# Giving the probability ring, the value accumulators and the output buffers an initial semaphore credit, and moving two bias-row loads onto the output-store semaphores

A Trainium2 kernel in raw Bass, reviewed for correctness before it was run.

## The reference

~~~python
import numpy as np
import jax
import jax.numpy as jnp
def _softmax(x, axis=-1):
    return jax.nn.softmax(x, axis=axis)
def _gelu(x):
    return jax.nn.gelu(x, approximate=True)
def _silu(x):
    return jax.nn.silu(x)
def _sigmoid(x):
    return jax.nn.sigmoid(x)
def _layernorm(x, axis=-1, eps=1e-05):
    m = jnp.mean(x, axis=axis, keepdims=True)
    v = jnp.var(x, axis=axis, keepdims=True)
    return (x - m) / jnp.sqrt(v + eps)
def _scatter_add(tgt, idx, src, axis=0):
    return tgt.at[idx].add(src)
def _segment_sum(src, seg, n):
    return jax.ops.segment_sum(src, seg, n)
kernel_name = 'mk_seq_preln_d1_jaxref_r8_21dd88'
def setup_inputs(seed: int=0):
    np.random.seed(seed)
    _w = jnp.asarray
    def _L0_attn_setup():
        import jax, jax.numpy as jnp
        import numpy as np
        import math
        D_MODEL, N_HEADS, D_K, D_C, D_HR = (128, 8, 128, 32, 32)
        B, S = (4, 256)
        key = jax.random.key(seed)
        ks = jax.random.split(key, 17)
        def lin(k, fan_in, fan_out):
            lim = 1.0 / math.sqrt(fan_in)
            kw, kb = jax.random.split(k)
            W = jax.random.uniform(kw, (fan_in, fan_out), jnp.float32, -lim, lim)
            b = jax.random.uniform(kb, (fan_out,), jnp.float32, -lim, lim)
            return (W, b)
        W_DQ, b_DQ = lin(ks[0], D_MODEL, D_C)
        W_UQ, b_UQ = lin(ks[1], D_C, N_HEADS * D_K)
        W_DKV, b_DKV = lin(ks[2], D_MODEL, D_C)
        W_UK, b_UK = lin(ks[3], D_C, N_HEADS * D_K)
        W_UV, b_UV = lin(ks[4], D_C, N_HEADS * D_K)
        W_QR, b_QR = lin(ks[5], D_C, N_HEADS * D_HR)
        W_KR, b_KR = lin(ks[6], D_MODEL, D_HR)
        W_O, b_O = lin(ks[7], N_HEADS * D_K, D_MODEL)
        h_t = jax.random.normal(ks[8], (B, S, D_MODEL), jnp.float32)
        return {'h_t': h_t, 'W_DQ': W_DQ, 'b_DQ': b_DQ, 'W_UQ': W_UQ, 'b_UQ': b_UQ, 'W_DKV': W_DKV, 'b_DKV': b_DKV, 'W_UK': W_UK, 'b_UK': b_UK, 'W_UV': W_UV, 'b_UV': b_UV, 'W_QR': W_QR, 'b_QR': b_QR, 'W_KR': W_KR, 'b_KR': b_KR, 'W_O': W_O, 'b_O': b_O}
    _L0_attn_in = _L0_attn_setup()
    def _L0_ffn_setup():
        import jax, jax.numpy as jnp
        import numpy as np
        BLOCK = 16
        _GRID = jnp.array([0.0, 0.5, 1.0, 1.5, 2.0, 3.0, 4.0, 6.0], dtype=jnp.float32)
        _MID = jnp.array([0.25, 0.75, 1.25, 1.75, 2.5, 3.5, 5.0], dtype=jnp.float32)
        def fp4_quant_dequant(x):
            shape = x.shape
            xb = x.reshape(shape[:-1] + (shape[-1] // BLOCK, BLOCK))
            scale = jnp.max(jnp.abs(xb), axis=-1, keepdims=True) / 6.0
            scale = jnp.maximum(scale, jnp.float32(1e-12))
            xn = xb / scale
            idx = jnp.searchsorted(_MID, jnp.abs(xn))
            q = _GRID[idx] * jnp.sign(xn) * scale
            return q.reshape(shape)
        def fp4_linear(x, w):
            xq = fp4_quant_dequant(x)
            wq = fp4_quant_dequant(w)
            return jnp.einsum('bsk,nk->bsn', xq, wq)
        key = jax.random.key(seed)
        k1, k2, k3, k4 = jax.random.split(key, 4)
        H, I = (128, 352)
        x = jax.random.normal(k1, (4, 512, H), dtype=jnp.float32)
        w_gate = jax.random.normal(k2, (I, H), dtype=jnp.float32) * 0.02
        w_up = jax.random.normal(k3, (I, H), dtype=jnp.float32) * 0.02
        w_down = jax.random.normal(k4, (H, I), dtype=jnp.float32) * 0.02
        return {'x': x, 'w_gate': w_gate, 'w_up': w_up, 'w_down': w_down}
    _L0_ffn_in = _L0_ffn_setup()
    _d = {'L0_attn_h_t': _L0_attn_in['h_t'], 'L0_attn_W_DQ': _L0_attn_in['W_DQ'], 'L0_attn_b_DQ': _L0_attn_in['b_DQ'], 'L0_attn_W_UQ': _L0_attn_in['W_UQ'], 'L0_attn_b_UQ': _L0_attn_in['b_UQ'], 'L0_attn_W_DKV': _L0_attn_in['W_DKV'], 'L0_attn_b_DKV': _L0_attn_in['b_DKV'], 'L0_attn_W_UK': _L0_attn_in['W_UK'], 'L0_attn_b_UK': _L0_attn_in['b_UK'], 'L0_attn_W_UV': _L0_attn_in['W_UV'], 'L0_attn_b_UV': _L0_attn_in['b_UV'], 'L0_attn_W_QR': _L0_attn_in['W_QR'], 'L0_attn_b_QR': _L0_attn_in['b_QR'], 'L0_attn_W_KR': _L0_attn_in['W_KR'], 'L0_attn_b_KR': _L0_attn_in['b_KR'], 'L0_attn_W_O': _L0_attn_in['W_O'], 'L0_attn_b_O': _L0_attn_in['b_O'], 'L0_ffn_w_gate': _L0_ffn_in['w_gate'], 'L0_ffn_w_up': _L0_ffn_in['w_up'], 'L0_ffn_w_down': _L0_ffn_in['w_down']}
    _x0 = _d['L0_attn_h_t']
    _d['L0_attn_h_t'] = jax.random.normal(jax.random.fold_in(jax.random.key(seed), 1), (8, 1024, 128), dtype=_x0.dtype)
    del _x0
    return _d
def reference(L0_attn_h_t, L0_attn_W_DQ, L0_attn_b_DQ, L0_attn_W_UQ, L0_attn_b_UQ, L0_attn_W_DKV, L0_attn_b_DKV, L0_attn_W_UK, L0_attn_b_UK, L0_attn_W_UV, L0_attn_b_UV, L0_attn_W_QR, L0_attn_b_QR, L0_attn_W_KR, L0_attn_b_KR, L0_attn_W_O, L0_attn_b_O, L0_ffn_w_gate, L0_ffn_w_up, L0_ffn_w_down):
    def _L0_attn_ref(h_t, W_DQ, b_DQ, W_UQ, b_UQ, W_DKV, b_DKV, W_UK, b_UK, W_UV, b_UV, W_QR, b_QR, W_KR, b_KR, W_O, b_O):
        import jax, jax.numpy as jnp
        import numpy as np
        import math
        D_MODEL, N_HEADS, D_K, D_C, D_HR = (128, 8, 128, 32, 32)
        B, S = (4, 256)
        b, s, _ = h_t.shape
        c_q = h_t @ W_DQ + b_DQ
        c_kv = h_t @ W_DKV + b_DKV
        q_c = (c_q @ W_UQ + b_UQ).reshape(b, s, N_HEADS, D_K).transpose(0, 2, 1, 3)
        k_c = (c_kv @ W_UK + b_UK).reshape(b, s, N_HEADS, D_K).transpose(0, 2, 1, 3)
        v_c = (c_kv @ W_UV + b_UV).reshape(b, s, N_HEADS, D_K).transpose(0, 2, 1, 3)
        q_r = (c_q @ W_QR + b_QR).reshape(b, s, N_HEADS, D_HR).transpose(0, 2, 1, 3)
        k_r = (h_t @ W_KR + b_KR)[:, None, :, :]
        k_r = jnp.broadcast_to(k_r, (b, N_HEADS, s, D_HR))
        q = jnp.concatenate([q_c, q_r], axis=-1)
        k = jnp.concatenate([k_c, k_r], axis=-1)
        scale = 1.0 / math.sqrt(D_K + D_HR)
        scores = jnp.einsum('bhsd,bhtd->bhst', q, k) * scale
        attn = jax.nn.softmax(scores, axis=-1)
        o = jnp.einsum('bhst,bhtd->bhsd', attn, v_c)
        o = o.transpose(0, 2, 1, 3).reshape(b, s, N_HEADS * D_K)
        return o @ W_O + b_O
    def _L0_ffn_ref(x, w_gate, w_up, w_down):
        import jax, jax.numpy as jnp
        import numpy as np
        BLOCK = 16
        _GRID = jnp.array([0.0, 0.5, 1.0, 1.5, 2.0, 3.0, 4.0, 6.0], dtype=jnp.float32)
        _MID = jnp.array([0.25, 0.75, 1.25, 1.75, 2.5, 3.5, 5.0], dtype=jnp.float32)
        def fp4_quant_dequant(x):
            shape = x.shape
            xb = x.reshape(shape[:-1] + (shape[-1] // BLOCK, BLOCK))
            scale = jnp.max(jnp.abs(xb), axis=-1, keepdims=True) / 6.0
            scale = jnp.maximum(scale, jnp.float32(1e-12))
            xn = xb / scale
            idx = jnp.searchsorted(_MID, jnp.abs(xn))
            q = _GRID[idx] * jnp.sign(xn) * scale
            return q.reshape(shape)
        def fp4_linear(x, w):
            xq = fp4_quant_dequant(x)
            wq = fp4_quant_dequant(w)
            return jnp.einsum('bsk,nk->bsn', xq, wq)
        gate = fp4_linear(x, w_gate)
        y = fp4_linear(x, w_up)
        h = jax.nn.silu(gate) * y
        return fp4_linear(h, w_down)
    x = L0_attn_h_t
    x = x + _L0_attn_ref(_layernorm(x, axis=-1), L0_attn_W_DQ, L0_attn_b_DQ, L0_attn_W_UQ, L0_attn_b_UQ, L0_attn_W_DKV, L0_attn_b_DKV, L0_attn_W_UK, L0_attn_b_UK, L0_attn_W_UV, L0_attn_b_UV, L0_attn_W_QR, L0_attn_b_QR, L0_attn_W_KR, L0_attn_b_KR, L0_attn_W_O, L0_attn_b_O)
    x = x + _L0_ffn_ref(_layernorm(x, axis=-1), L0_ffn_w_gate, L0_ffn_w_up, L0_ffn_w_down)
    return x
_drawn_inputs = setup_inputs
def setup_inputs(seed=0):
    import zlib
    import numpy as np
    out = dict(_drawn_inputs(seed))
    spreads = {}
    factors = {'L0_attn_W_DQ': 8.0,
     'L0_attn_b_DQ': 8.0,
     'L0_attn_W_UQ': 8.0,
     'L0_attn_b_UQ': 8.0,
     'L0_attn_W_DKV': 8.0,
     'L0_attn_b_DKV': 4.212,
     'L0_attn_W_UK': 8.0,
     'L0_attn_b_UK': 8.0,
     'L0_attn_W_UV': 3.285,
     'L0_attn_W_QR': 8.0,
     'L0_attn_b_QR': 8.0,
     'L0_attn_W_KR': 8.0,
     'L0_attn_b_KR': 8.0,
     'L0_attn_b_O': 2.979,
     'L0_ffn_w_gate': 5.741,
     'L0_ffn_w_up': 5.637,
     'L0_ffn_w_down': 5.66}
    for name, (base, spread) in spreads.items():
        noise = np.random.default_rng([zlib.crc32(name.encode()), seed]).standard_normal(out[name].shape)
        drawn = base * np.exp(spread * noise) if base else spread * noise
        out[name] = jnp.asarray(drawn.astype(out[name].dtype))
    for name, factor in factors.items():
        out[name] = (out[name] * factor).astype(out[name].dtype)
    return out
~~~

## The kernel before

This version passed the check below.

~~~python
from contextlib import ExitStack
import concourse.bass as bass
from concourse import mybir
F32 = mybir.dt.float32
F32R = mybir.dt.float32r
BF16 = mybir.dt.bfloat16
F16 = mybir.dt.float16
U32 = mybir.dt.uint32
ALU = mybir.AluOpType
ACT = mybir.ActivationFunctionType
AX = mybir.AxisListType
P = 128
LN_EPS = 1e-5
FP4_BLOCK = 16
FP4_MAX = 6.0
FP4_MIN_SCALE = 1e-12
EXPONENT_BITS = 0x7F800000
ROUND_HALF = 1.5 * 2.0 ** 22
TIES_DOWN = 1.0 - 2.0 ** -24
class Chain:
    def __init__(self, sem, per_pass):
        self.sem, self.per_pass = sem, per_pass
    def begin(self, eng, index):
        self.eng, self.base, self.n = eng, index * self.per_pass, 0
    def link(self, ins):
        self.n += 1
        ins.then_inc(self.sem, 1)
        self.eng.wait_ge(self.sem, self.base + self.n)
    def end(self):
        assert self.n == self.per_pass, (self.n, self.per_pass)
def mla_fp4_ffn_kernel(nc, x, W_DQ, b_DQ, W_UQ, b_UQ, W_DKV, b_DKV, W_UK, b_UK, W_UV, b_UV,
                       W_QR, b_QR, W_KR, b_KR, W_O, b_O, w_gate, w_up, w_down, out):
    B, S, D = x.shape
    DC = W_DQ.shape[1]
    DR = W_KR.shape[1]
    H = W_QR.shape[1] // DR
    DK = W_UQ.shape[1] // H
    I = w_gate.shape[0]
    LAT = DC + DR
    NT = S // P
    HALF = 512
    NSTEP = 2 * NT
    CW = 3 * DC + 1
    SCALE = float(DK + DR) ** -0.5
    NRING = 4
    LAG = 3
    IK = [(k, min(P, I - k)) for k in range(0, I, P)]
    NB_X, NB_H = D // FP4_BLOCK, I // FP4_BLOCK
    assert 2 * LAT == P and D == P and DK == P and NT * P == S
    with ExitStack() as ctx:
        def sb(name, shape, dt=F32):
            return ctx.enter_context(nc.sbuf_tensor(name, shape, dt))
        def bank(name):
            return ctx.enter_context(nc.psum_tensor(name, [P, HALF], F32))
        def sem(name):
            return ctx.enter_context(nc.semaphore(name))
        scores_ps = [bank(f"scores_ps{i}") for i in range(2)]
        rowmax_ps = [bank(f"rowmax_ps{i}") for i in range(2)]
        values_ps = [bank(f"values_ps{i}") for i in range(2)]
        miscA, miscB = bank("miscA"), bank("miscB")
        misc = [miscA, miscB]
        ident = sb("ident", [P, P])
        ones_row = sb("ones_row", [1, P])
        minus_half = sb("minus_half", [P, NT])
        wd = sb("wd", [P, 2 * LAT])
        wdq = sb("wdq", [P, DC])
        bias_k = sb("bias_k", [P, 1])
        bias_q = sb("bias_q", [DC, 1])
        wuq = sb("wuq", [DC + 1, H * DK])
        wuk = sb("wuk", [DC, H * DK])
        wuv = sb("wuv", [DC + 1, H * DK])
        wqr = sb("wqr", [DC + 1, H * DR])
        wo = sb("wo", [P, H, D])
        bo_row = sb("bo_row", [1, D])
        bdkv_row = sb("bdkv_row", [1, DC])
        wraw = sb("wraw", [P, 2 * len(IK), P])
        wdown_raw = sb("wdown_raw", [P, I])
        head_t = sb("head_t", [P, 2, 3 * (DC + 1)])
        absorb = sb("absorb", [DC + 1, H, 2 * LAT])
        wvo = sb("wvo", [P, H * DC // P, D])
        bias_row = sb("bias_row", [1, D])
        bias_c = sb("bias_c", [P, DC])
        wq_x = sb("wq_x", [P, 2 * len(IK), P])
        wq_down = sb("wq_down", [P, I])
        wgu_t = sb("wgu_t", [P, 2, I])
        wdown_t = sb("wdown_t", [P, len(IK), D])
        x_in = sb("x_in", [P, NT, D])
        x_keep = sb("x_keep", [P, NT, D])
        stats = sb("stats", [P, NT, 6])
        mean = sb("mean", [P, NT])
        var_eps = sb("var_eps", [P, NT])
        rstd = sb("rstd", [P, NT])
        xn = sb("xn", [P, NT, D])
        xn_t = sb("xn_t", [P, S])
        k_hi2 = sb("k_hi2", [P, S], F32R)
        keys = sb("keys", [P, S], F32R)
        keys_one = sb("keys_one", [LAT + 2, S], F32R)
        cq = sb("cq", [DC + 1, S])
        c_full = sb("c_full", [P, NT, DC])
        c_rest = sb("c_rest", [P, NT, DC])
        cval = sb("cval", [P, NT, CW + 1], BF16)
        q_hi = [sb(f"q_hi{i}", [P, S], F32R) for i in range(2)]
        q_lo = [sb(f"q_lo{i}", [LAT + 2, S], F32R) for i in range(2)]
        tile_max = sb("tile_max", [P, NT, 2])
        row_max = sb("row_max", [P, NT])
        shift_hi = sb("shift_hi", [NT, P], F32R)
        shift_lo = sb("shift_lo", [NT, P], F32R)
        prob = sb("prob", [P, NRING, HALF])
        prob_lo = sb("prob_lo", [P, NRING, HALF], F16)
        prob_hi = prob[:, :, :].bitcast(BF16).rearrange("p r (n two) -> p r n two", two=2)[:, :, :, 1]
        ctx_sum = sb("ctx_sum", [P, 2, 4, DC])
        row_sum_inv = sb("row_sum_inv", [P, 2, 4])
        context = sb("context", [P, NT, H * DC])
        context_t = sb("context_t", [P, H * DC])
        x2 = sb("x2", [P, NT, D])
        stats2 = sb("stats2", [P, NT, 6])
        mean2 = sb("mean2", [P, NT])
        ln_tmp = sb("ln_tmp", [P, 5, NT])
        var_eps2 = sb("var_eps2", [P, NT])
        rstd2 = sb("rstd2", [P, NT])
        x2n = sb("x2n", [P, D])
        xq = sb("xq", [P, D])
        xq_t = sb("xq_t", [P, P])
        tanh_g = sb("tanh_g", [P, I])
        gated = sb("gated", [P, I])
        hidden = sb("hidden", [P, I])
        hq = sb("hq", [P, I])
        hq_t = sb("hq_t", [P, len(IK) * P])
        y = sb("y", [P, 2, D])
        blk_max = sb("blk_max", [P, NB_H])
        blk_scale = sb("blk_scale", [P, NB_H])
        blk_inv = sb("blk_inv", [P, NB_H])
        quant_a = sb("quant_a", [P, I])
        quant_b = sb("quant_b", [P, I])
        x_loaded, w_loaded = sem("x_loaded"), sem("w_loaded")
        out_stored = [sem(f"out_stored{i}") for i in range(2)]
        consts_ready, pool_step = sem("consts_ready"), sem("pool_step")
        setup_pe, setup_act = sem("setup_pe"), sem("setup_act")
        chain_s = Chain(sem("chain_s"), 9 * (2 * len(IK) + 1))
        weights_quantized = sem("weights_quantized")
        x_kept, var_ready, rstd_ready, xn_ready = sem("x_kept"), sem("var_ready"), sem("rstd_ready"), sem("xn_ready")
        xn_transposed, xn_t_ready = sem("xn_transposed"), sem("xn_t_ready")
        k_projected, k_hi_ready, k_lo_ready = sem("k_projected"), sem("k_hi_ready"), sem("k_lo_ready")
        cq_projected, cq_ready = sem("cq_projected"), sem("cq_ready")
        c_projected, c_ready = sem("c_projected"), sem("c_ready")
        chain_a = Chain(sem("chain_a"), 7)
        q_projected, q_hi_ready, q_lo_ready = sem("q_projected"), sem("q_hi_ready"), sem("q_lo_ready")
        probe_ready, probe_reduced = sem("probe_ready"), sem("probe_reduced")
        max_ready, max_transposed = sem("max_ready"), sem("max_transposed")
        shift_ready, shift_loaded = sem("shift_ready"), sem("shift_loaded")
        scores_ready, prob_ready, prob_lo_ready = sem("scores_ready"), sem("prob_ready"), sem("prob_lo_ready")
        prob_used = [sem(f"prob_used{i}") for i in range(NRING)]
        values_used = [sem(f"values_used{i}") for i in range(2)]
        chain_h = Chain(sem("chain_h"), 2)
        context_ready = sem("context_ready")
        ctx_transposed, ctx_t_ready = sem("ctx_transposed"), sem("ctx_t_ready")
        attn_out, x2_ready = sem("attn_out"), sem("x2_ready")
        var2_ready, rstd2_ready = sem("var2_ready"), sem("rstd2_ready")
        xq_ready, xq_transposed, xq_t_ready = sem("xq_ready"), sem("xq_transposed"), sem("xq_t_ready")
        gate_up, tanh_ready, hq_ready = sem("gate_up"), sem("tanh_ready"), sem("hq_ready")
        hq_transposed, hq_t_ready = sem("hq_transposed"), sem("hq_t_ready")
        down, y_ready = sem("down"), sem("y_ready")
        chain_x = Chain(sem("chain_x"), 3)
        chain_f = Chain(sem("chain_f"), 19)
        N_LOADS = 25
        def quantize(dve, chain, dst, src, n):
            rows = src.shape[0]
            nb = n // FP4_BLOCK
            bmax, scale, inv = blk_max[:rows, :nb], blk_scale[:rows, :nb], blk_inv[:rows, :nb]
            a, b = quant_a[:rows, :n], quant_b[:rows, :n]
            def blocks(t):
                return t.rearrange("p (n k) -> p n k", k=FP4_BLOCK)
            def spread(t):
                return t.unsqueeze(2).to_broadcast([rows, nb, FP4_BLOCK])
            chain.link(nc.vector.tensor_reduce(bmax, blocks(src), AX.X, ALU.max, apply_absolute_value=True))
            chain.link(nc.vector.tensor_scalar(scale, bmax, 1.0 / FP4_MAX, FP4_MIN_SCALE, ALU.mult, ALU.max))
            chain.link(nc.vector.reciprocal(inv, scale))
            chain.link(nc.vector.tensor_tensor(blocks(a), blocks(src), spread(inv), ALU.mult))
            chain.link(nc.vector.tensor_scalar(b.bitcast(U32), a.bitcast(U32), EXPONENT_BITS, None, ALU.bitwise_and))
            chain.link(nc.vector.tensor_scalar(b, b, 1.0, ROUND_HALF, ALU.max, ALU.mult))
            chain.link(nc.vector.scalar_tensor_tensor(out=a, in0=a, scalar=TIES_DOWN, in1=b, op0=ALU.mult, op1=ALU.add))
            chain.link(nc.vector.tensor_tensor(a, a, b, ALU.subtract))
            return nc.vector.tensor_tensor(blocks(dst), blocks(a), spread(scale), ALU.mult)
        def aggregate(chain, stats_, mean_, var_eps_):
            total, diff, squares, var, between = (ln_tmp[:, k, :] for k in range(5))
            nc.vector.tensor_tensor(total, stats_[:, :, 1], stats_[:, :, 4], ALU.add)
            nc.vector.tensor_tensor(diff, stats_[:, :, 1], stats_[:, :, 4], ALU.subtract)
            chain.link(nc.vector.tensor_tensor(squares, stats_[:, :, 2], stats_[:, :, 5], ALU.add))
            nc.vector.tensor_scalar(mean_[:, :], total, 0.5, None, ALU.mult)
            nc.vector.tensor_scalar(var, squares, 1.0 / D, LN_EPS, ALU.mult, ALU.add)
            chain.link(nc.vector.scalar_tensor_tensor(out=between, in0=diff, scalar=0.25, in1=diff,
                                                      op0=ALU.mult, op1=ALU.mult))
            return nc.vector.tensor_tensor(var_eps_[:, :], var, between, ALU.add)
        block = ctx.enter_context(nc.Block())
        @block.sync
        def _(sp):
            def load(dst, src):
                sp.dma_start(dst, src).then_inc(w_loaded, 16)
                count[0] += 1
            count = [0]
            sp.dma_start(x_in[:, :, :], x[0].rearrange("(j p) d -> p j d", p=P)).then_inc(x_loaded, 16)
            for r in range(2):
                load(wd[:, r * LAT:r * LAT + DC], W_DKV)
                load(wd[:, r * LAT + DC:(r + 1) * LAT], W_KR)
                load(bias_k[r * LAT:r * LAT + DC, :], b_DKV.rearrange("(p a) -> p a", a=1))
                load(bias_k[r * LAT + DC:(r + 1) * LAT, :], b_KR.rearrange("(p a) -> p a", a=1))
            load(wdq[:, :], W_DQ)
            load(bias_q[:, :], b_DQ.rearrange("(p a) -> p a", a=1))
            load(wuq[0:DC, :], W_UQ)
            load(wuq[DC:DC + 1, :], b_UQ.rearrange("(a n) -> a n", a=1))
            load(wuk[:, :], W_UK)
            load(wuv[0:DC, :], W_UV)
            load(wuv[DC:DC + 1, :], b_UV.rearrange("(a n) -> a n", a=1))
            load(wqr[0:DC, :], W_QR)
            load(wqr[DC:DC + 1, :], b_QR.rearrange("(a n) -> a n", a=1))
            load(wo[:, :, :], W_O.rearrange("(h p) n -> p h n", p=P))
            load(bo_row[:, :], b_O.rearrange("(a n) -> a n", a=1))
            load(bdkv_row[:, :], b_DKV.rearrange("(a n) -> a n", a=1))
            for g, w in enumerate((w_gate, w_up)):
                full = len(IK) - 1
                load(wraw[:, g * len(IK):g * len(IK) + full, :], w[0:full * P, :].rearrange("(t p) n -> p t n", p=P))
                load(wraw[0:IK[-1][1], g * len(IK) + full, :], w[full * P:I, :])
            load(wdown_raw[:, :], w_down)
            assert count[0] == N_LOADS, count
            def batch(b, last):
                for h in range(H):
                    n = b * H + h
                    sp.wait_ge(shift_ready, 2 * (n + 1))
                    sp.dma_start(q_lo[h % 2][LAT:LAT + 1, :].bitcast(F32).rearrange("a (j s) -> a j s", s=P), shift_hi[:, :].bitcast(F32))\
                      .then_inc(shift_loaded, 16)
                    sp.dma_start(q_lo[h % 2][LAT + 1:LAT + 2, :].bitcast(F32).rearrange("a (j s) -> a j s", s=P), shift_lo[:, :].bitcast(F32))\
                      .then_inc(shift_loaded, 16)
                    if h == 0 and not last:
                        sp.wait_ge(xn_ready, b + 1)
                        sp.wait_ge(x_kept, b + 1)
                        sp.dma_start(x_in[:, :, :], x[bass.ds(b + 1, 1), :, :].rearrange("a (j p) d -> p (a j) d", p=P))\
                          .then_inc(x_loaded, 16)
                for j in range(NT):
                    sp.wait_ge(y_ready, b * NT + j + 1)
                    sp.dma_start(out[bass.ds(b, 1), j * P:(j + 1) * P, :].rearrange("a p d -> (a p) d"), y[:, j % 2, :])\
                      .then_inc(out_stored[j % 2], 16)
            with sp.Fori(0, B - 1) as b:
                batch(b, False)
            batch(B - 1, True)
            for r in range(2):
                sp.wait_ge(out_stored[r], 16 * B * NT // 2)
        @block.gpsimd
        def _(pool):
            pool.memset(ident[:, :], 0.0).then_inc(pool_step, 1)
            pool.wait_ge(pool_step, 1)
            pool.affine_select(out=ident[:, :], in_=ident[:, :], compare_op=ALU.not_equal, fill=1.0, base=0,
                               pattern=[[-1, P]], channel_multiplier=1).then_inc(consts_ready, 1)
            with pool.Fori(0, B) as b:
                pool.wait_ge(var_ready, b + 1)
                pool.wait_ge(consts_ready, 6)
                pool.tensor_tensor(rstd[:, :], var_eps[:, :], minus_half[:, :], ALU.pow).then_inc(rstd_ready, 1)
                for h in range(H):
                    n = b * H + h
                    for u in range(NSTEP):
                        r = u % NRING
                        pool.wait_ge(prob_ready, NSTEP * n + u + 1)
                        pool.tensor_tensor(prob_lo[:, r, :], prob[:, r, :], prob_hi[:, r, :], ALU.subtract)\
                            .then_inc(prob_lo_ready, 1)
                pool.wait_ge(var2_ready, b + 1)
                pool.tensor_tensor(rstd2[:, :], var_eps2[:, :], minus_half[:, :], ALU.pow).then_inc(rstd2_ready, 1)
        @block.scalar
        def _(act):
            act.wait_ge(w_loaded, 16 * N_LOADS)
            for r in range(2):
                nc.scalar.mul(absorb[:, :, r * LAT + DC:(r + 1) * LAT], wqr[:, :].rearrange("p (h d) -> p h d", h=H), SCALE)
            for h in range(H):
                act.wait_ge(setup_pe, 2 * h + 1)
                nc.scalar.copy(head_t[:, h % 2, :], miscA[:, 0:3 * (DC + 1)]).then_inc(setup_act, 1)
                act.wait_ge(setup_pe, 2 * h + 2)
                for r in range(2):
                    nc.scalar.mul(absorb[:, h, r * LAT:r * LAT + DC], miscB[0:DC + 1, 0:DC], SCALE).then_inc(setup_act, 1)
                row = h * DC % P
                nc.scalar.copy(wvo[row:row + DC, h * DC // P, :], miscB[0:DC, P:2 * P]).then_inc(setup_act, 1)
            act.wait_ge(setup_pe, 2 * H + 1)
            nc.scalar.copy(bias_row[:, :], scores_ps[0][0:1, 0:D]).then_inc(setup_act, 1)
            nc.scalar.copy(bias_c[:, :], scores_ps[1][:, 0:DC]).then_inc(setup_act, 1)
            act.wait_ge(setup_pe, 2 * H + 2)
            nc.scalar.copy(wgu_t[:, 0, :], miscA[:, 0:I]).then_inc(setup_act, 1)
            nc.scalar.copy(wgu_t[:, 1, :], miscB[:, 0:I]).then_inc(setup_act, 1)
            act.wait_ge(setup_pe, 2 * H + 3)
            for t, (k, m) in enumerate(IK):
                nc.scalar.copy(wdown_t[0:m, t, :], scores_ps[0][0:m, t * P:(t + 1) * P]).then_inc(setup_act, 1)
            def q_high(n, h):
                for half in range(2):
                    cols = slice(half * HALF, (half + 1) * HALF)
                    act.wait_ge(q_projected, 2 * n + half + 1)
                    nc.scalar.copy(q_hi[h % 2][:, cols], misc[half][:, :]).then_inc(q_hi_ready, 1)
            with act.Fori(0, B) as b:
                act.wait_ge(x_loaded, 16 * (b + 1))
                nc.scalar.copy(x_keep[:, :, :], x_in[:, :, :]).then_inc(x_kept, 1)
                for half in range(2):
                    cols = slice(half * HALF, (half + 1) * HALF)
                    act.wait_ge(xn_transposed, 2 * b + half + 1)
                    nc.scalar.copy(xn_t[:, cols], misc[half][:, :]).then_inc(xn_t_ready, 1)
                for half in range(2):
                    cols = slice(half * HALF, (half + 1) * HALF)
                    act.wait_ge(k_projected, 2 * b + half + 1)
                    for rows, dst in ((slice(0, LAT), keys), (slice(0, LAT), keys_one), (slice(LAT, P), k_hi2)):
                        nc.scalar.activation(dst[rows, cols], misc[half][rows, :], ACT.Identity,
                                             bias=bias_k[rows, 0:1]).then_inc(k_hi_ready, 1)
                for half in range(2):
                    cols = slice(half * HALF, (half + 1) * HALF)
                    act.wait_ge(cq_projected, 2 * b + half + 1)
                    nc.scalar.activation(cq[0:DC, cols], misc[half][0:DC, :], ACT.Identity,
                                         bias=bias_q[:, 0:1]).then_inc(cq_ready, 1)
                q_high(b * H, 0)
                q_high(b * H + 1, 1)
                for h in range(H):
                    n = b * H + h
                    for u in range(NSTEP):
                        act.wait_ge(scores_ready, NSTEP * n + u + 1)
                        act.wait_ge(prob_used[u % NRING], NSTEP // NRING * n + u // NRING)
                        nc.scalar.activation(prob[:, u % NRING, :], scores_ps[u % 2][:, :], ACT.Exp).then_inc(prob_ready, 1)
                    if h + 2 < H:
                        q_high(n + 2, h + 2)
                for j in range(NT):
                    act.wait_ge(ctx_transposed, b * NT + j + 1)
                    nc.scalar.copy(context_t[:, :], miscA[:, 0:H * DC]).then_inc(ctx_t_ready, 1)
                for j in range(NT):
                    i = b * NT + j
                    act.wait_ge(xq_transposed, i + 1)
                    nc.scalar.copy(xq_t[:, :], miscA[:, 0:P]).then_inc(xq_t_ready, 1)
                    act.wait_ge(gate_up, i + 1)
                    nc.scalar.activation(tanh_g[:, :], miscB[:, 0:I], ACT.Tanh, scale=0.5).then_inc(tanh_ready, 1)
                    act.wait_ge(hq_transposed, i + 1)
                    for t, (k, m) in enumerate(IK):
                        nc.scalar.copy(hq_t[0:m, t * P:(t + 1) * P], miscA[0:m, t * P:(t + 1) * P]).then_inc(hq_t_ready, 1)
        @block.vector
        def _(dve):
            nc.vector.memset(ones_row[:, :], 1.0).then_inc(consts_ready, 1)
            nc.vector.memset(minus_half[:, :], -0.5).then_inc(consts_ready, 1)
            nc.vector.memset(keys_one[LAT:LAT + 2, :].bitcast(F32), 1.0).then_inc(consts_ready, 1)
            nc.vector.memset(cq[DC:DC + 1, :], 1.0).then_inc(consts_ready, 1)
            nc.vector.memset(cval[:, :, 3 * DC:CW], 1.0).then_inc(consts_ready, 1)
            chain_s.begin(dve, 0)
            dve.wait_ge(w_loaded, 16 * N_LOADS)
            for t in range(2 * len(IK)):
                rows = IK[t % len(IK)][1]
                chain_s.link(quantize(dve, chain_s, wq_x[0:rows, t, :], wraw[0:rows, t, :], D))
            chain_s.link(quantize(dve, chain_s, wq_down[:, :], wdown_raw[:, :], I))
            chain_s.end()
            def q_low(n, h):
                for half in range(2):
                    cols = slice(half * HALF, (half + 1) * HALF)
                    dve.wait_ge(q_hi_ready, 2 * n + half + 1)
                    nc.vector.tensor_tensor(q_lo[h % 2][0:LAT, cols], misc[half][0:LAT, :],
                                            q_hi[h % 2][0:LAT, cols], ALU.subtract).then_inc(q_lo_ready, 1)
            def probe_max(n, k):
                dve.wait_ge(probe_ready, NSTEP * n + k + 1)
                nc.vector.tensor_reduce(tile_max[:, k // 2, k % 2:k % 2 + 1], rowmax_ps[k % 2][:, :], AX.X, ALU.max)\
                    .then_inc(probe_reduced, 1)
            def shift(n):
                dve.wait_ge(probe_reduced, NSTEP * (n + 1))
                nc.vector.tensor_reduce(row_max[:, :], tile_max[:, :, :], AX.X, ALU.max).then_inc(max_ready, 1)
                dve.wait_ge(max_transposed, n + 1)
                nc.vector.tensor_scalar(shift_hi[:, :], miscA[0:NT, 0:P], -1.0, None, ALU.mult).then_inc(shift_ready, 1)
                dve.wait_ge(shift_ready, 2 * n + 1)
                nc.vector.scalar_tensor_tensor(out=shift_lo[:, :], in0=miscA[0:NT, 0:P], scalar=-1.0, in1=shift_hi[:, :],
                                               op0=ALU.mult, op1=ALU.subtract).then_inc(shift_ready, 1)
            def normalize(n, h, half):
                dve.wait_ge(prob_used[NRING - 1], NSTEP // NRING * n + 2 * half + 2)
                acc = values_ps[half][:, 0:4 * CW].rearrange("p (s c) -> p s c", c=CW)
                nc.vector.tensor_reduce(ctx_sum[:, half, :, :], acc[:, :, 0:3 * DC].rearrange("p s (k d) -> p s d k", k=3),
                                        AX.X, ALU.add)
                ins = nc.vector.reciprocal(row_sum_inv[:, half, :], acc[:, :, 3 * DC])
                chain_h.link(ins)
                nc.vector.tensor_tensor(context[:, 4 * half:4 * half + 4, h * DC:(h + 1) * DC], ctx_sum[:, half, :, :],
                                        row_sum_inv[:, half, :].unsqueeze(2).to_broadcast([P, 4, DC]),
                                        ALU.mult).then_inc(values_used[half], 1)
            with dve.Fori(0, B) as b:
                chain_a.begin(dve, b)
                dve.wait_ge(x_loaded, 16 * (b + 1))
                for j in range(NT):
                    ins = nc.vector.bn_stats(stats[:, j, :], x_in[:, j, :])
                chain_a.link(ins)
                aggregate(chain_a, stats, mean, var_eps).then_inc(var_ready, 1)
                dve.wait_ge(rstd_ready, b + 1)
                for j in range(NT):
                    ins = nc.vector.tensor_scalar(xn[:, j, :], x_in[:, j, :], mean[:, j:j + 1], rstd[:, j:j + 1],
                                                  ALU.subtract, ALU.mult)
                ins.then_inc(xn_ready, 1)
                for half in range(2):
                    cols = slice(half * HALF, (half + 1) * HALF)
                    dve.wait_ge(k_hi_ready, 6 * b + 3 * half + 3)
                    nc.vector.scalar_tensor_tensor(out=keys[LAT:P, cols], in0=misc[half][LAT:P, :],
                                                   scalar=bias_k[LAT:P, 0:1], in1=k_hi2[LAT:P, cols],
                                                   op0=ALU.add, op1=ALU.subtract).then_inc(k_lo_ready, 1)
                dve.wait_ge(c_projected, b + 1)
                dve.wait_ge(setup_act, 4 * H + 2)
                cp = miscA[:, 0:NT * DC].rearrange("p (j d) -> p j d", d=DC)
                chain_a.link(nc.vector.tensor_tensor(c_full[:, :, :], cp, bias_c[:, :].unsqueeze(1).to_broadcast([P, NT, DC]),
                                                     ALU.add))
                hi, mid, lo = (cval[:, :, (2 - k) * DC:(3 - k) * DC] for k in range(3))
                chain_a.link(nc.vector.tensor_copy(hi, c_full[:, :, :]))
                chain_a.link(nc.vector.tensor_tensor(c_rest[:, :, :], c_full[:, :, :], hi, ALU.subtract))
                chain_a.link(nc.vector.tensor_copy(mid, c_rest[:, :, :]))
                nc.vector.tensor_tensor(lo, c_rest[:, :, :], mid, ALU.subtract).then_inc(c_ready, 1)
                chain_a.end()
                q_low(b * H, 0)
                q_low(b * H + 1, 1)
                for k in range(NSTEP):
                    probe_max(b * H, k)
                shift(b * H)
                for h in range(H):
                    n = b * H + h
                    chain_h.begin(dve, n)
                    if h + 1 < H:
                        for k in range(NSTEP):
                            probe_max(n + 1, k)
                    normalize(n, h, 0)
                    if h + 1 < H:
                        shift(n + 1)
                    normalize(n, h, 1)
                    if h + 2 < H:
                        q_low(n + 2, h + 2)
                    chain_h.end()
                chain_x.begin(dve, b)
                for j in range(NT):
                    dve.wait_ge(attn_out, b * NT + j + 1)
                    if j == 0:
                        dve.wait_ge(x_kept, b + 1)
                    ins = nc.vector.tensor_tensor(x2[:, j, :], miscB[:, 0:D], x_keep[:, j, :], ALU.add)
                    ins.then_inc(x2_ready, 1)
                    dve.wait_ge(x2_ready, b * NT + j + 1)
                    ins = nc.vector.bn_stats(stats2[:, j, :], x2[:, j, :])
                chain_x.link(ins)
                aggregate(chain_x, stats2, mean2, var_eps2).then_inc(var2_ready, 1)
                dve.wait_ge(rstd2_ready, b + 1)
                chain_x.end()
                for j in range(NT):
                    i = b * NT + j
                    chain_f.begin(dve, i)
                    chain_f.link(nc.vector.tensor_scalar(x2n[:, :], x2[:, j, :], mean2[:, j:j + 1], rstd2[:, j:j + 1],
                                                         ALU.subtract, ALU.mult))
                    quantize(dve, chain_f, xq[:, :], x2n[:, :], D).then_inc(xq_ready, 1)
                    dve.wait_ge(gate_up, i + 1)
                    dve.wait_ge(tanh_ready, i + 1)
                    chain_f.link(nc.vector.scalar_tensor_tensor(out=gated[:, :], in0=tanh_g[:, :], scalar=1.0,
                                                                in1=miscB[:, 0:I], op0=ALU.add, op1=ALU.mult))
                    chain_f.link(nc.vector.scalar_tensor_tensor(out=hidden[:, :], in0=gated[:, :], scalar=0.5,
                                                                in1=miscA[:, 0:I], op0=ALU.mult, op1=ALU.mult))
                    quantize(dve, chain_f, hq[:, :], hidden[:, :], I).then_inc(hq_ready, 1)
                    chain_f.end()
                    dve.wait_ge(down, i + 1)
                    dve.wait_ge(out_stored[j % 2], 16 * (b * (NT // 2) + j // 2))
                    nc.vector.tensor_tensor(y[:, j % 2, :], miscB[:, 0:D], x2[:, j, :], ALU.add).then_inc(y_ready, 1)
        @block.tensor
        def _(pe):
            mm = nc.tensor.matmul
            tr = nc.tensor.transpose
            pe.wait_ge(w_loaded, 16 * N_LOADS)
            pe.wait_ge(consts_ready, 6)
            W = DC + 1
            mm(scores_ps[1][:, 0:DC], ones_row[:, :], bdkv_row[:, :], start=True, stop=True)
            for h in range(H):
                cols = slice(h * DK, (h + 1) * DK)
                if h > 0:
                    pe.wait_ge(setup_act, 4 * h)
                tr(miscA[:, 0:W], wuq[:, cols], ident[0:W, 0:W])
                tr(miscA[:, W:W + DC], wuk[:, cols], ident[0:DC, 0:DC])
                mm(miscA[:, W + DC:2 * W], ones_row[:, :], ones_row[:, 0:1], start=True, stop=True)
                tr(miscA[:, 2 * W:3 * W], wuv[:, cols], ident[0:W, 0:W]).then_inc(setup_pe, 1)
                pe.wait_ge(setup_act, 4 * h + 1)
                ht = head_t[:, h % 2, :]
                mm(miscB[0:W, 0:DC], ht[:, 0:W], ht[:, W:W + DC], start=True, stop=True)
                mm(miscB[0:DC, P:2 * P], ht[:, 2 * W:2 * W + DC], wo[:, h, :], start=True, stop=True)
                mm(scores_ps[0][0:1, 0:D], ht[:, 3 * W - 1:3 * W], wo[:, h, :], start=(h == 0), stop=False)\
                    .then_inc(setup_pe, 1)
            mm(scores_ps[0][0:1, 0:D], ones_row[:, 0:1], bo_row[:, :], start=False, stop=True).then_inc(setup_pe, 1)
            pe.wait_ge(setup_act, 4 * H + 2)
            pe.wait_ge(chain_s.sem, chain_s.per_pass)
            for g in range(2):
                for t, (k, m) in enumerate(IK):
                    last = tr(misc[g][:, k:k + m], wq_x[0:m, g * len(IK) + t, :], ident[0:m, 0:m])
            last.then_inc(setup_pe, 1)
            for t, (k, m) in enumerate(IK):
                last = tr(scores_ps[0][0:m, t * P:(t + 1) * P], wq_down[:, k:k + m], ident[:, :])
            last.then_inc(setup_pe, 1)
            pe.wait_ge(setup_act, 4 * H + 4 + len(IK))
            def q_project(n, h):
                if h == 0:
                    pe.wait_ge(c_ready, b_now[0] + 1)
                    pe.wait_ge(cq_ready, 2 * (b_now[0] + 1))
                else:
                    pe.wait_ge(q_hi_ready, 2 * n)
                    pe.wait_ge(q_lo_ready, 2 * n)
                    if h >= 2:
                        pe.wait_ge(shift_ready, 2 * n)
                for half in range(2):
                    mm(misc[half][:, :], absorb[:, h, :], cq[:, half * HALF:(half + 1) * HALF], start=True, stop=True)\
                        .then_inc(q_projected, 1)
            def probe(n, h, k):
                if k == 0:
                    pe.wait_ge(q_hi_ready, 2 * (n + 1))
                if h > 0 or k >= 2:
                    pe.wait_ge(probe_reduced, NSTEP * n + k - 1)
                j, half = k // 2, k % 2
                mm(rowmax_ps[half][:, :], q_hi[h % 2][:, j * P:(j + 1) * P], keys[:, half * HALF:(half + 1) * HALF],
                   start=True, stop=True).then_inc(probe_ready, 1)
            def shift_turn(n, h):
                pe.wait_ge(max_ready, n + 1)
                done = 2 * (n + 1) if h > 0 else 2 * (n + 2)
                pe.wait_ge(q_hi_ready, done)
                pe.wait_ge(q_lo_ready, done)
                tr(miscA[0:NT, 0:P], row_max[:, :], ident[:, :]).then_inc(max_transposed, 1)
            def score(n, h, u):
                half, t = u // NT, u % NT
                cols = slice(half * HALF, (half + 1) * HALF)
                if u == 0:
                    pe.wait_ge(shift_loaded, 32 * (n + 1))
                    pe.wait_ge(q_lo_ready, 2 * (n + 1))
                if u >= 2:
                    pe.wait_ge(prob_ready, NSTEP * n + u - 1)
                bank_ = scores_ps[u % 2]
                mm(bank_[:, :], keys[:, t * P:(t + 1) * P], q_hi[h % 2][:, cols], start=True, stop=False)
                mm(bank_[:, :], keys_one[:, t * P:(t + 1) * P], q_lo[h % 2][:, cols], start=False, stop=True)\
                    .then_inc(scores_ready, 1)
            def values(n, v):
                half, t, r = v // NT, v % NT, v % NRING
                if t == 0:
                    pe.wait_ge(values_used[half], n)
                pe.wait_ge(prob_ready, NSTEP * n + v + 1)
                pe.wait_ge(prob_lo_ready, NSTEP * n + v + 1)
                for s in range(4):
                    blk = slice(s * P, (s + 1) * P)
                    mm(values_ps[half][:, s * CW:(s + 1) * CW], prob_hi[:, r, blk], cval[:, t, 0:CW],
                       start=(t == 0 and s == 0), stop=False, skip_group_check=True)
                    last = mm(values_ps[half][:, s * CW + DC:(s + 1) * CW], prob_lo[:, r, blk], cval[:, t, DC:CW],
                              start=False, stop=(t == NT - 1), skip_group_check=True)
                last.then_inc(prob_used[r], 1)
            PROBES = [2, 1] * 5 + [1]
            b_now = [None]
            with pe.Fori(0, B) as b:
                b_now[0] = b
                pe.wait_ge(xn_ready, b + 1)
                for j in range(NT):
                    last = tr(misc[j // 4][:, j % 4 * P:(j % 4 + 1) * P], xn[:, j, :], ident[:, :])
                    if j % 4 == 3:
                        last.then_inc(xn_transposed, 1)
                pe.wait_ge(xn_t_ready, 2 * (b + 1))
                for half in range(2):
                    mm(misc[half][:, :], wd[:, :], xn_t[:, half * HALF:(half + 1) * HALF], start=True, stop=True)\
                        .then_inc(k_projected, 1)
                for half in range(2):
                    pe.wait_ge(k_hi_ready, 6 * b + 3 * half + 3)
                    pe.wait_ge(k_lo_ready, 2 * b + half + 1)
                    mm(misc[half][0:DC, :], wdq[:, :], xn_t[:, half * HALF:(half + 1) * HALF], start=True, stop=True)\
                        .then_inc(cq_projected, 1)
                pe.wait_ge(cq_ready, 2 * b + 1)
                for j in range(NT):
                    last = mm(miscA[:, j * DC:(j + 1) * DC], xn_t[:, j * P:(j + 1) * P], wd[:, 0:DC], start=True, stop=True)
                last.then_inc(c_projected, 1)
                q_project(b * H, 0)
                q_project(b * H + 1, 1)
                for k in range(NSTEP):
                    probe(b * H, 0, k)
                shift_turn(b * H, 0)
                for h in range(H):
                    n = b * H + h
                    k = 0
                    for u in range(NSTEP + LAG):
                        if u < NSTEP:
                            score(n, h, u)
                        if h + 1 < H:
                            if u < len(PROBES):
                                for _ in range(PROBES[u]):
                                    probe(n + 1, h + 1, k)
                                    k += 1
                            if u == 13:
                                shift_turn(n + 1, h + 1)
                        if u == NSTEP and h + 2 < H:
                            q_project(n + 2, h + 2)
                        if u >= LAG:
                            values(n, u - LAG)
                for half in range(2):
                    pe.wait_ge(values_used[half], H * (b + 1))
                for j in range(NT):
                    i = b * NT + j
                    if j > 0:
                        pe.wait_ge(x2_ready, i)
                    for k in range(2):
                        last = tr(miscA[:, k * P:(k + 1) * P], context[:, j, k * P:(k + 1) * P], ident[:, :])
                    last.then_inc(ctx_transposed, 1)
                    pe.wait_ge(ctx_t_ready, i + 1)
                    for k in range(2):
                        mm(miscB[:, 0:D], context_t[:, k * P:(k + 1) * P], wvo[:, k, :], start=(k == 0), stop=False)
                    mm(miscB[:, 0:D], ones_row[:, :], bias_row[:, :], start=False, stop=True).then_inc(attn_out, 1)
                for j in range(NT):
                    i = b * NT + j
                    pe.wait_ge(xq_ready, i + 1)
                    tr(miscA[:, 0:P], xq[:, :], ident[:, :]).then_inc(xq_transposed, 1)
                    pe.wait_ge(xq_t_ready, i + 1)
                    mm(miscB[:, 0:I], xq_t[:, :], wgu_t[:, 0, :], start=True, stop=True)
                    mm(miscA[:, 0:I], xq_t[:, :], wgu_t[:, 1, :], start=True, stop=True).then_inc(gate_up, 1)
                    pe.wait_ge(hq_ready, i + 1)
                    for t, (k, m) in enumerate(IK):
                        last = tr(miscA[0:m, t * P:(t + 1) * P], hq[:, k:k + m], ident[:, :])
                    last.then_inc(hq_transposed, 1)
                    pe.wait_ge(hq_t_ready, len(IK) * (i + 1))
                    for t, (k, m) in enumerate(IK):
                        last = mm(miscB[:, 0:D], hq_t[0:m, t * P:(t + 1) * P], wdown_t[0:m, t, :],
                                  start=(t == 0), stop=(t == len(IK) - 1))
                    last.then_inc(down, 1)
                pe.wait_ge(y_ready, NT * (b + 1))
_INS = ['h_t', 'W_DQ', 'b_DQ', 'W_UQ', 'b_UQ', 'W_DKV', 'b_DKV', 'W_UK', 'b_UK', 'W_UV', 'b_UV', 'W_QR', 'b_QR',
        'W_KR', 'b_KR', 'W_O', 'b_O']
_INS = [f'L0_attn_{n}' for n in _INS] + ['L0_ffn_w_gate', 'L0_ffn_w_up', 'L0_ffn_w_down']
_OUTS = [((8, 1024, 128), 'float32')]
def kernel(**inputs):
    import numpy as _np
    import concourse.bacc as _bacc
    from concourse import mybir as _mybir
    from concourse.bass_utils import run_bass_kernel_spmd as _run
    nc = _bacc.Bacc("TRN2", target_bir_lowering=False, num_devices=1)
    arrays, args = {}, []
    for name in _INS:
        a = _np.ascontiguousarray(inputs[name])
        arrays[f"in_{name}_dram"] = a
        args.append(nc.dram_tensor(f"in_{name}_dram", a.shape, _mybir.dt.from_np(a.dtype), kind="ExternalInput").ap())
    for i, (shape, dtype) in enumerate(_OUTS):
        dt = _mybir.dt.from_np(_np.dtype(dtype))
        args.append(nc.dram_tensor(f"out_{i}_dram", shape, dt, kind="ExternalOutput").ap())
    mla_fp4_ffn_kernel(nc, *args)
    r = _run(nc, [arrays], core_ids=[0])
    got = tuple(r.results[0][f"out_{i}_dram"] for i in range(len(_OUTS)))
    return got[0]
~~~

## The change

The kernel keeps its arithmetic but starts three sets of reuse semaphores at one credit, so each first-use wait has a real increment to meet. The vector engine credits `values_used` with memsets of `row_sum_inv`, and the tensor engine credits the four `prob_used` slots with identity transposes into `scores_ps[1]`. The loads of `bo_row` and `bdkv_row` credit `out_stored[0]` and `out_stored[1]`, and so leave the weight-load count. Every wait on these semaphores is raised by one unit.

~~~diff
--- before.py
+++ after.py
@@ -161,9 +161,9 @@
         hq_transposed, hq_t_ready = sem("hq_transposed"), sem("hq_t_ready")
         down, y_ready = sem("down"), sem("y_ready")
         chain_x = Chain(sem("chain_x"), 3)
         chain_f = Chain(sem("chain_f"), 19)
-        N_LOADS = 25
+        N_LOADS = 23
         def quantize(dve, chain, dst, src, n):
             rows = src.shape[0]
             nb = n // FP4_BLOCK
             bmax, scale, inv = blk_max[:rows, :nb], blk_scale[:rows, :nb], blk_inv[:rows, :nb]
@@ -213,10 +213,10 @@
             load(wuv[DC:DC + 1, :], b_UV.rearrange("(a n) -> a n", a=1))
             load(wqr[0:DC, :], W_QR)
             load(wqr[DC:DC + 1, :], b_QR.rearrange("(a n) -> a n", a=1))
             load(wo[:, :, :], W_O.rearrange("(h p) n -> p h n", p=P))
-            load(bo_row[:, :], b_O.rearrange("(a n) -> a n", a=1))
-            load(bdkv_row[:, :], b_DKV.rearrange("(a n) -> a n", a=1))
+            sp.dma_start(bo_row[:, :], b_O.rearrange("(a n) -> a n", a=1)).then_inc(out_stored[0], 16)
+            sp.dma_start(bdkv_row[:, :], b_DKV.rearrange("(a n) -> a n", a=1)).then_inc(out_stored[1], 16)
             for g, w in enumerate((w_gate, w_up)):
                 full = len(IK) - 1
                 load(wraw[:, g * len(IK):g * len(IK) + full, :], w[0:full * P, :].rearrange("(t p) n -> p t n", p=P))
                 load(wraw[0:IK[-1][1], g * len(IK) + full, :], w[full * P:I, :])
@@ -242,9 +242,9 @@
             with sp.Fori(0, B - 1) as b:
                 batch(b, False)
             batch(B - 1, True)
             for r in range(2):
-                sp.wait_ge(out_stored[r], 16 * B * NT // 2)
+                sp.wait_ge(out_stored[r], 16 * (B * NT // 2 + 1))
         @block.gpsimd
         def _(pool):
             pool.memset(ident[:, :], 0.0).then_inc(pool_step, 1)
             pool.wait_ge(pool_step, 1)
@@ -313,9 +313,9 @@
                 for h in range(H):
                     n = b * H + h
                     for u in range(NSTEP):
                         act.wait_ge(scores_ready, NSTEP * n + u + 1)
-                        act.wait_ge(prob_used[u % NRING], NSTEP // NRING * n + u // NRING)
+                        act.wait_ge(prob_used[u % NRING], NSTEP // NRING * n + u // NRING + 1)
                         nc.scalar.activation(prob[:, u % NRING, :], scores_ps[u % 2][:, :], ACT.Exp).then_inc(prob_ready, 1)
                     if h + 2 < H:
                         q_high(n + 2, h + 2)
                 for j in range(NT):
@@ -331,8 +331,10 @@
                     for t, (k, m) in enumerate(IK):
                         nc.scalar.copy(hq_t[0:m, t * P:(t + 1) * P], miscA[0:m, t * P:(t + 1) * P]).then_inc(hq_t_ready, 1)
         @block.vector
         def _(dve):
+            for half in range(2):
+                nc.vector.memset(row_sum_inv[:, half, :], 1.0).then_inc(values_used[half], 1)
             nc.vector.memset(ones_row[:, :], 1.0).then_inc(consts_ready, 1)
             nc.vector.memset(minus_half[:, :], -0.5).then_inc(consts_ready, 1)
             nc.vector.memset(keys_one[LAT:LAT + 2, :].bitcast(F32), 1.0).then_inc(consts_ready, 1)
             nc.vector.memset(cq[DC:DC + 1, :], 1.0).then_inc(consts_ready, 1)
@@ -362,9 +364,9 @@
                 dve.wait_ge(shift_ready, 2 * n + 1)
                 nc.vector.scalar_tensor_tensor(out=shift_lo[:, :], in0=miscA[0:NT, 0:P], scalar=-1.0, in1=shift_hi[:, :],
                                                op0=ALU.mult, op1=ALU.subtract).then_inc(shift_ready, 1)
             def normalize(n, h, half):
-                dve.wait_ge(prob_used[NRING - 1], NSTEP // NRING * n + 2 * half + 2)
+                dve.wait_ge(prob_used[NRING - 1], NSTEP // NRING * n + 2 * half + 3)
                 acc = values_ps[half][:, 0:4 * CW].rearrange("p (s c) -> p s c", c=CW)
                 nc.vector.tensor_reduce(ctx_sum[:, half, :, :], acc[:, :, 0:3 * DC].rearrange("p s (k d) -> p s d k", k=3),
                                         AX.X, ALU.add)
                 ins = nc.vector.reciprocal(row_sum_inv[:, half, :], acc[:, :, 3 * DC])
@@ -446,16 +448,18 @@
                                                                 in1=miscA[:, 0:I], op0=ALU.mult, op1=ALU.mult))
                     quantize(dve, chain_f, hq[:, :], hidden[:, :], I).then_inc(hq_ready, 1)
                     chain_f.end()
                     dve.wait_ge(down, i + 1)
-                    dve.wait_ge(out_stored[j % 2], 16 * (b * (NT // 2) + j // 2))
+                    dve.wait_ge(out_stored[j % 2], 16 * (b * (NT // 2) + j // 2 + 1))
                     nc.vector.tensor_tensor(y[:, j % 2, :], miscB[:, 0:D], x2[:, j, :], ALU.add).then_inc(y_ready, 1)
         @block.tensor
         def _(pe):
             mm = nc.tensor.matmul
             tr = nc.tensor.transpose
             pe.wait_ge(w_loaded, 16 * N_LOADS)
             pe.wait_ge(consts_ready, 6)
+            for r in range(2):
+                pe.wait_ge(out_stored[r], 16)
             W = DC + 1
             mm(scores_ps[1][:, 0:DC], ones_row[:, :], bdkv_row[:, :], start=True, stop=True)
             for h in range(H):
                 cols = slice(h * DK, (h + 1) * DK)
@@ -473,8 +477,10 @@
                     .then_inc(setup_pe, 1)
             mm(scores_ps[0][0:1, 0:D], ones_row[:, 0:1], bo_row[:, :], start=False, stop=True).then_inc(setup_pe, 1)
             pe.wait_ge(setup_act, 4 * H + 2)
             pe.wait_ge(chain_s.sem, chain_s.per_pass)
+            for r in range(NRING):
+                tr(scores_ps[1][:, 0:P], ident[:, :], ident[:, :]).then_inc(prob_used[r], 1)
             for g in range(2):
                 for t, (k, m) in enumerate(IK):
                     last = tr(misc[g][:, k:k + m], wq_x[0:m, g * len(IK) + t, :], ident[0:m, 0:m])
             last.then_inc(setup_pe, 1)
@@ -522,9 +528,9 @@
                     .then_inc(scores_ready, 1)
             def values(n, v):
                 half, t, r = v // NT, v % NT, v % NRING
                 if t == 0:
-                    pe.wait_ge(values_used[half], n)
+                    pe.wait_ge(values_used[half], n + 1)
                 pe.wait_ge(prob_ready, NSTEP * n + v + 1)
                 pe.wait_ge(prob_lo_ready, NSTEP * n + v + 1)
                 for s in range(4):
                     blk = slice(s * P, (s + 1) * P)
@@ -577,9 +583,9 @@
                             q_project(n + 2, h + 2)
                         if u >= LAG:
                             values(n, u - LAG)
                 for half in range(2):
-                    pe.wait_ge(values_used[half], H * (b + 1))
+                    pe.wait_ge(values_used[half], H * (b + 1) + 1)
                 for j in range(NT):
                     i = b * NT + j
                     if j > 0:
                         pe.wait_ge(x2_ready, i)
~~~

## The check

The check is the build for the chip, then a run in the instruction-level simulator with its race detector on. The run must end, and the outputs must be finite and agree with the reference within bounds. The ways it can end:

A. it passes
B. a data race: two accesses to the same memory (SBUF, PSUM or DRAM) that nothing orders, a PSUM bank conflict among them
C. a semaphore race: a wait that different increments can meet, or an increment or clear that is not ordered with a wait and can change what the wait sees
D. deadlock or hang: instructions wait on each other for ever, whether the build finds the cycle, the simulator stops, or the run times out
E. NaN or inf turns up in an output or on the way
F. wrong values: finite, but they differ from the reference by more than the check allows
G. a read of memory that was never written or still holds another tile's data, or an access out of bounds
H. the build refuses the kernel: no space, an operand or instruction that the hardware rules do not allow, or a check of the builder such as low-precision accumulation
I. the chip stops the program with an error

## The review, before the run

Constants: B=8, H=8, NT=8, NSTEP=16, NRING=4. The changed semaphores are `w_loaded`, `out_stored`, `prob_used` and `values_used`.

**`w_loaded`.** The remaining `load` calls are 8 (the `r` loop) + 2 (`wdq`, `bias_q`) + 2 (`wuq`) + 1 (`wuk`) + 2 (`wuv`) + 2 (`wqr`) + 1 (`wo`) + 4 (`wraw`) + 1 (`wdown_raw`) = 23. That matches `N_LOADS = 23` and the assert. The waits in ACT, DVE and PE all use `16 * N_LOADS`.

**`bo_row` and `bdkv_row`.** Only PE reads them, in the two matmuls against `ones_row`. Both follow `pe.wait_ge(out_stored[r], 16)`, so each read is ordered after its DMA. `bias_k` has its own load of `b_DKV`.

**`out_stored`.** Before row j of batch b, slot j%2 has had 4b + j//2 stores plus the load. The wait `16 * (b * (NT // 2) + j // 2 + 1)` asks for exactly that. A store is issued only after `y_ready`, which DVE raises after this wait, so two DMAs are never in flight on one of these semaphores. The first store also comes after PE's wait for 16, through `down`, so it cannot stand in for the load. The last wait is 16·33 = 528, against 32 stores and one load.

**`prob_used`.** There are four increments per slot per head, plus the credit. ACT at (n,u) needs 4n + u//4 earlier uses, and the code waits for that plus 1. For half 0, `normalize` needs v=3 and v=7 on slot 3, which is 4n+2 plus 1, matching `+ 2 * half + 3`. For half 1 it needs 4n+5, reached after v=15. All increments come from PE in program order. PE may run past DVE's threshold, but it could before the change too.

**Crediting transposes.** They write `scores_ps[1][:, 0:P]`. The previous reader is ACT's copy to `bias_c`, whose increment is number 4H+2 of `setup_act`. PE has already executed `pe.wait_ge(setup_act, 4 * H + 2)`. `ident` is covered by `consts_ready` 6: five DVE memsets and one Pool op, a count the new memsets do not touch.

The four transposes overwrite one another on one engine. The Trainium skill's TensorE page says matmuls start and complete in program order. `values` already issues overlapping PE writes with no wait between them. The first real score in that bank uses `start=True`, so nothing left by the transposes is accumulated. No other engine uses the bank at that point.

**`values_used`.** The memset gives 1 and each `normalize` adds 1. PE at head n waits for `n + 1`, meaning head n−1 is drained. After the heads it waits for `H * (b + 1) + 1`. Every wait on this semaphore is updated.

**`row_sum_inv`.** The memset comes before the reciprocal on the same engine. It is also ordered explicitly: PE waits on `values_used[half]` before the values that lead to the `prob_used[3]` increment `normalize` waits for. The filler 1.0 is overwritten before it is read.

**Deadlock.** The memsets wait for nothing. SP issues all the setup loads before its first wait. The transposes depend only on setup steps, and ACT's setup never waits on `prob_used`. No cycle appears.

**Fori expressions.** Only constants are added to existing register expressions. The largest changed `prob_used` value is 257, below counts already in use such as 2048 on `shift_loaded`.

**Numerics and build.** No arithmetic changes. The FP32 transposes into FP32 PSUM use a form the kernel already uses. There is no new tensor or semaphore.

The place that deserves the least trust is the four back-to-back transposes into one region of `scores_ps[1]`. They rely on same-engine ordering and on ACT having finished with the bank, and both are accounted for above.

A 91%, B 3%, C 2%, D 1%, E 0.5%, F 1%, G 0.5%, H 0.8%, I 0.2%

Forecast: A

## The result

The version passed the check.

## Which parts matter

Each of these was run through the same check:

- the change without its part at lines 217 to 246 (from `load(bo_row[:, :], b_O.rearrange("(a n) -> a n", a=1))`) of the kernel before: was refused by the build ("AssertionError: [25] /   line 634, in kernel: mla_fp4_ffn_kernel(nc, *args) /   line 195, in mla_fp4_ffn_kernel: @block.sync")
- the change without its part at lines 317 to 335 (from `act.wait_ge(prob_used[u % NRING], NSTEP // NRING * n + u // NRING)`) of the kernel before: deadlocked ("DeadlockException: Deadlock detected! / simulate(): machine quiescent with 7 timeline(s) still parked — deadlock: /   core 0 I-106: parked on SemWait { wait: SyncWait { sync_type: semaphore, id: 131, ant_name: Some("shift_ready"), wait_mode: sem_ge_reg, wait_value: None, wait_reg: Some("SP_tmp_103") }, receive_overhead_ns: 0 }")
- the change without its part at lines 366 to 450 (from `dve.wait_ge(prob_used[NRING - 1], NSTEP // NRING * n + 2 * half + 2)`) of the kernel before: failed with a data race ("PsumBankConflict: PSUM bank conflict (core 0): DVE READ(values_ps0) and the earlier PE WRITE(values_ps0) both use PSUM bank 4, partitions 0-31, and nothing orders them: the earlier instruction is PE instruction #214 and engine DVE is only synchronized with PE instructions through #206. Two engines may not access one 2048-byte PSUM bank within the same 32-partition quadrant at the same time, reads included and whether or not their bytes overlap (here partitions 0-127 on PE and 0-127 on DVE): the bank is one single-ported RAM per partition and the hardware")

## Why

The change adds one increment to each of eight semaphores and raises every wait on them by one unit. It holds because each credit is paired with every wait on its semaphore, and each crediting instruction touches memory that is idle or ordered.

**Load count.** Two loads leave `w_loaded`, so `N_LOADS` goes from 25 to 23. With the sync-engine part left out, both rows went through `load` again and the build refused the kernel with "AssertionError: [25]". That fits `assert count[0] == N_LOADS, count`.

**`values_used` credit.** The memsets of `row_sum_inv` meet the first `pe.wait_ge(values_used[half], n + 1)`. One run left out these memsets together with ACT's raised wait, and it deadlocked.

The code gives this cycle for that run. PE issues `score` for u=0 to 3 and six probes of head 1 (2+1+2+1), then stops in `values(0, 0)`, where `values_used[0]` is 0 and the wait asks for 1. The only other increment of that semaphore is in `normalize(0, 0, 0)`. On DVE that call stands after the sixteen `probe_max(1, k)` calls, and the seventh of those waits for a probe that PE issues only after `values(0, 0)`.

The tool message names `shift_ready` on SP. SP is a bystander: `shift(1)` stands later still on DVE. ACT's wait could not decide that run, because with four scores issued ACT never gets past its `scores_ready` wait for u=4.

**`prob_used` credit.** Each slot starts at 1 from the identity transposes. `normalize` for half 0 of head n must see v=3 and v=7 on slot 3, so the count is 4n + 2 + 1, as `+ 2 * half + 3` says. With that part left out the old `+ 2` remained, and for head 0 the credit plus v=3 met it. DVE's sixteenth `probe_max(1, k)` still placed it after v=4 to 6, because PE issues that probe at u=10, just before `values(0, 7)`. That left the eight matmuls of v=7, which write `values_ps[0]`, unordered; instructions #206 and #214 in the message fit this. The run reported a PSUM bank conflict between a DVE read and a PE write of `values_ps0`. A wait left one unit low after a credit can let the reader in one ring turn early.

ACT's raised wait states the same rule for a slot of `prob` that PE reads, and through `prob_ready` for the slot of `prob_lo` that the Pool engine writes. In this loop ACT's wait on `scores_ready` already gives that order: with `LAG = 3` and `NRING = 4`, PE issues the `score` of a step after the previous `values` on the same slot. By the code, a low ACT wait would therefore not expose the slot here. Keeping the old ACT wait alone was not run.

**Scratch writes of the transposes.** They go to `scores_ps[1]`, last read by ACT's copy to `bias_c`. That copy carries increment 4H+2 of `setup_act`, and PE has passed `pe.wait_ge(setup_act, 4 * H + 2)`. The next use of the bank is a score matmul with `start=True`. Placing the transposes just before that wait would have raced the copy; this was not run.

**`out_stored`.** DVE's wait for row j asks for the load plus 4b + j//2 stores. SP issues a store only after `y_ready`, which follows that wait, so load and store are never in flight together on one semaphore. PE reads the two bias rows only after `pe.wait_ge(out_stored[r], 16)`.

The evidence does not settle every part. The run that restored `normalize`'s wait also restored the `y` wait, and the bank conflict came first, so the `y` wait was not tested by itself. Dropping PE's wait for the bias rows, the crediting transposes or PE's raised `values_used` waits was not run. The code says that without the transposes ACT would park at its first Exp, where `prob_used[0]` must be 1.

## On a chip

A simulator pass does not show how the four crediting transposes into one region of `scores_ps[1]` finish on silicon. The Trainium skill's TensorE page says matmuls complete in program order, and the code lets no other engine into that bank meanwhile. No chip run is shown.

## The review in hindsight

The forecast was right. The step that decided it was counting each semaphore with its credit: "For half 0, `normalize` needs v=3 and v=7 on slot 3, which is 4n+2 plus 1, matching `+ 2 * half + 3`." The run that restored the old threshold failed exactly there, with a bank conflict on `values_ps0`.

The load count of 23 and the statement that the memset gives `values_used` its first 1 were also borne out, by the build assertion and by the deadlock.

One weighting is open to question. The review gave least trust to the four transposes, which no run shown leaves out, while the two runs that failed in the simulator turned on a missing credit and on a threshold that lacked the extra unit. The review did the arithmetic for those places but did not say what one missed unit would do in each direction.

## What to carry to other kernels

When a semaphore is given an initial credit, list every wait on it in every engine and check that each rose by the same unit. A raised wait without its credit can deadlock, and a credit without the raised wait can let a reader into a PSUM bank with no order against PE's writes; the runs here show both. Check also that the instruction carrying the credit touches memory no other engine is using. In a deadlock, work out the cycle from code order, since the engine the message names may only be a bystander.
